# A change to a kernel

A Trainium2 kernel in raw Bass. Each change is traced through the code before it is run; then its result is given, and at the end why.

## The inputs

The reference program's inputs, by name, type and shape:

~~~text
x: float32 [8, 512, 512]
ctx_1024: float32 [8, 77, 512]
L0_ffn_w1: float32 [2048, 512]
L0_ffn_b1: float32 [2048]
L0_ffn_w2: float32 [512, 2048]
L0_ffn_b2: float32 [512]
~~~

## The kernel

This version passes the check below. Parts that the changes do not touch are left out, as marked.

~~~python
import concourse.bass as bass
from concourse import mybir
from concourse.alu_op_type import AluOpType as ALU
from contextlib import ExitStack
ACT = mybir.ActivationFunctionType
AX = mybir.AxisListType.X
F32 = mybir.dt.float32
BF16 = mybir.dt.bfloat16
P = 128
B, S, D = 8, 512, 512
T = 77
FF = 2048
Q = S // P
K = D // P
NF = FF // P
NT = B * Q
BIG = 1.0e30
EPS_LN = 1.0e-5
EPS_Q = 1.0e-8
MAGIC = 12582912.0
TWO23 = 8388608.0
C = P // B
CW = S // C + 1
SK = T + C - 1
RW = CW + 1
LAST = S - 1 - (C - 1) * CW
PAD = C * CW
DIAG = 40.0
OUT = 128.0
def constants(np):
    p = np.arange(P)
    c = RW - np.arange(RW, dtype=np.float32)
    step = np.eye(P) + np.where((p[:, None] // C == p[None, :] // C) & (p[:, None] == p[None, :] + 1), 1 / OUT, 0)
    first = np.where(p % C == 0, 0, BIG)
    begin = np.where(p % C == C - 1, RW - 1 - LAST, 0)
    return {
        "identity": np.eye(P, dtype=np.float32),
        "walk_step": step.astype(np.float32),
# ... lines 39 to 44 stand in the diff
            return stack.enter_context(nc.sbuf_tensor(name, shape, dt))
        def sem(name):
            return stack.enter_context(nc.semaphore(name))
        big = sb("big", [P, 4 * NF * S])
        xq_store = sb("xq_store", [P, NF * S])
        w1q_store = sb("w1q_store", [P, 2 * Q * S])
        w2q_store = sb("w2q_store", [P, 2 * Q * S])
        ctx_rows = sb("ctx_rows", [P, B, D])
        ybuf = sb("ybuf", [P, 4, 512])
        ident = sb("ident", [P, P])
        identb = sb("identb", [P, P], BF16)
# ... lines 56 to 71 stand in the diff
        aff = sb("aff", [P, 6, NF])
        qrow = sb("qrow", [1, 8])
        qsc = sb("qsc", [P, 2, 2])
        onesr = sb("onesr", [1, P])
        hmax = sb("hmax", [P, B * 4])
        x2_dram = nc.dram_tensor("x2_dram", (B, P, Q, D), F32, kind="Internal").ap()
        h_dram = nc.dram_tensor("h_dram", (4, P, NF * S), F32, kind="Internal").ap()
        cost_dram = nc.dram_tensor("cost_dram", (B, C * (SK + 1) * CW), F32, kind="Internal").ap()
        s2_dram = nc.dram_tensor("s2_dram", (K, P), F32, kind="Internal").ap()
        half = 2 * NF * S
        X = big[:, 0:half].rearrange("p (b q d) -> p b q d", b=B, q=Q)
        Y2T = big[:, half:2 * half].rearrange("p (b k s) -> p b k s", b=B, k=K)
        H = big[:, :].rearrange("p (n f s) -> p n f s", n=4, f=NF)
        o = half
        R = big[:, o:o + (SK + 2) * RW]
        o += (SK + 2) * RW
        M = big[:, o:o + SK * RW]
        o += SK * RW
        COST = big[:, o:o + SK * CW]
        o += SK * CW
        L = big[:, o:o + SK * RW]
        o += SK * RW
        F = big[:, o:o + SK * RW]
        o += SK * RW
        assert o <= 2 * half
        ctxT = F[:, 0:K * B * T].rearrange("p (k n) -> p k n", k=K)
        dist = [z[:, 0:4 * PAD].rearrange("p (n s) -> p n s", n=4) for z in (R, M)]
        bbw = R[:, 4 * PAD:4 * PAD + 2 * Q * T].rearrange("p (n q i) -> p n q i", n=2, q=Q)
        tail = big[:, 2 * half - 2048:2 * half]
        spans = [tail[0:T, 264 * n:264 * n + 264].bitcast(BF16) for n in range(2)]
        path = [tail[0:T, 528 + 528 * n:528 + 528 * n + PAD] for n in range(2)]
        RAW = xq_store[:, :].rearrange("p (n s) -> p n s", n=NF)
        XQ = xq_store[:, :].bitcast(BF16).rearrange("p (b k s) -> p b k s", b=B, k=K)
        HQ = xq_store[:, :].bitcast(BF16).rearrange("p (n f s) -> p n f s", n=2, f=NF)
        Y = w1q_store[:, :].rearrange("p (n q d) -> p n q d", n=2, q=Q)
        YT = w2q_store[:, :].rearrange("p (n k s) -> p n k s", n=2, k=K)
        W1 = w1q_store[:, :].bitcast(BF16).rearrange("p (k f) -> p k f", k=K)
        W2 = w2q_store[:, :].bitcast(BF16).rearrange("p (f d) -> p f d", f=NF)
        XB = w1q_store[:, :].rearrange("p (n q d) -> p n q d", n=2, q=Q)
        s2row = ctx_rows[:, 0, :]
        b2row = ctx_rows[:, 1, :]
        brow = [ctx_rows[:, 2 + n, :] for n in range(6)]
# ... lines 114 to 119 stand in the diff
        s_raw = [sem(f"s_raw{n}") for n in range(3)]
        s_zero = sem("s_zero")
        s_gz = sem("s_gz")
        s_gw = [sem(f"s_gw{n}") for n in range(2)]
        s_cost = sem("s_cost")
        s_tiny = sem("s_tiny")
        s_wmax = sem("s_wmax")
        s_ctp = sem("s_ctp")
        s_ctc = sem("s_ctc")
        s_var = sem("s_var")
        s_sd = sem("s_sd")
        s_y = sem("s_y")
        s_ytp = sem("s_ytp")
        s_ytc = sem("s_ytc")
        s_bb = sem("s_bb")
        s_d = sem("s_d")
        s_d2 = sem("s_d2")
        s_s0 = sem("s_s0")
        s_rc = sem("s_rc")
        s_c = sem("s_c")
        s_v = sem("s_v")
        s_wt = sem("s_wt")
        s_wq = sem("s_wq")
        s_wtp = sem("s_wtp")
        s_wtc = sem("s_wtc")
        s_dp = sem("s_dp")
# ... lines 146 to 151 left out
        s_ex = sem("s_ex")
        s_x2 = sem("s_x2")
        s_nb = sem("s_nb")
        s_y2 = sem("s_y2")
# ... lines 156 to 176 left out
        s_o = sem("s_o")
        s_sum = sem("s_sum")
        s_out = [sem(f"s_out{n}") for n in range(2)]
        s_s2w = sem("s_s2w")
        s_s2r = sem("s_s2r")
        s_b1 = sem("s_b1")
        s_rows = sem("s_rows")
        block = stack.enter_context(nc.Block())
        x_v = x.rearrange("b (q p) d -> b p q d", p=P)
        out_v = out.rearrange("b (q p) d -> b p q d", p=P)
        w1_v = w1.rearrange("(n p) d -> p n d", p=P)
        w2_v = w2.rearrange("(n p) (h f) -> p n h f", p=P, h=4)
# ... lines 189 to 205 stand in the diff
            sp.wait_ge(s_zero, 1)
            for b in range(B):
                sp.dma_start(cost_dram[b, 0:C * SK * CW].rearrange("(c t) -> c t", c=C),
                             COST[C * b:C * b + C, :]).then_inc(s_gz, 16)
            sp.dma_start(cost_dram[:, C * SK * CW:].rearrange("b (o n) -> (b o) n", o=1),
                         COST[0:B, 0:C * CW]).then_inc(s_gz, 16)
            sp.wait_ge(s_gz, 16 * (B + 1))
            for b in range(B):
                sp.wait_ge(s_c, b + 1)
                skewed = cost_dram[b].rearrange("(c z) -> c z", c=C)[:, 0:T * CW]
                sp.dma_start(skewed.rearrange("c (i j) -> i c j", j=CW),
                             dist[b % 2][0:T, 3, :].rearrange("i (c j) -> i c j", j=CW)).then_inc(s_gw[b % 2], 16)
            for n in range(2):
                sp.wait_ge(s_gw[n], 16 * B // 2)
            for b in range(B):
                sp.dma_start(COST[C * b:C * b + C, :],
                             cost_dram[b, 0:C * SK * CW].rearrange("(c t) -> c t", c=C)).then_inc(s_cost, 16)
            sp.wait_ge(s_wq, NF)
            sp.dma_start(RAW.rearrange("p (n h) s -> p n h s", n=4), w2_v).then_inc(s_raw[2], 16)
            for b in range(B):
                sp.wait_ge(s_x2, (b + 1) * Q)
                sp.dma_start(x2_dram[b], X[:, b, :, :]).then_inc(s_spill, 16)
            sp.wait_ge(s_s2w, 16)
            sp.wait_ge(s_ex, B * Q)
            sp.dma_start(s2row, s2_dram.rearrange("n (o p) -> o (n p)", o=1).broadcast_to([P, D])).then_inc(s_s2r, 16)
            sp.dma_start(brow[0], b2.rearrange("(o n) -> o n", o=1).broadcast_to([P, D])).then_inc(s_s2r, 16)
            for n in range(4):
                for g in range(4):
                    sp.wait_ge(s_h, n * NF + 4 * g + 4)
                    sp.dma_start(h_dram[n, :, g * 2048:g * 2048 + 2048],
                                 H[:, n, 4 * g:4 * g + 4, :]).then_inc(s_hsp[n], 16)
            for i in range(B):
                if i == 0:
                    sp.wait_ge(s_spill, 16 * B)
                    sp.wait_ge(s_l1, B * NF)
# ... lines 241 to 257 left out
        @block.gpsimd
        def _(pool):
            g = nc.gpsimd
            g.memset(COST, 0.0).then_inc(s_zero, 1)
            g.memset(tiny[:, :], 1e-30).then_inc(s_tiny, 1)
            g.memset(onesr[:, :], 1.0).then_inc(s_tiny, 1)
            g.memset(magic[:, :], MAGIC).then_inc(s_tiny, 1)
            for n in range(2):
                g.memset(dist[n][0:T, 3, S:PAD], BIG).then_inc(s_tiny, 1)
            pool.wait_ge(s_const, 64)
            g.tensor_copy(identb[:, :], ident[:, :]).then_inc(s_tiny, 1)
            g.tensor_copy(walk[:, :], ybuf[:, 0, 0:P]).then_inc(s_tiny, 1)
# ... lines 270 to 287 stand in the diff
                    pool.wait_ge(s_ex, Q * (b - 1))
                g.tensor_tensor(path[b % 2], spans[0], spans[1], ALU.mult).then_inc(s_path, 1)
            pool.wait_ge(s_rows, 1)
            for i in range(B):
                pool.wait_ge(s_xb[i % 2], 16 * (i // 2 + 1))
                for q in range(Q):
                    g.tensor_tensor(XB[:, i % 2, q, :], XB[:, i % 2, q, :], b2row, ALU.add).then_inc(s_xbb, 1)
                for q in range(Q):
                    n = i * Q + q
                    pool.wait_ge(s_xbb, n + 1)
                    pool.wait_ge(s_o, n + 1)
                    g.tensor_tensor(XB[:, i % 2, q, :], XB[:, i % 2, q, :], ybuf[:, q, :], ALU.add).then_inc(s_sum, 1)
        @block.scalar
        def _(act):
            a = nc.scalar
            ID = ACT.Identity
            for n in range(2 * K):
# ... lines 305 to 313 stand in the diff
                if b >= 2:
                    act.wait_ge(s_c, b - 1)
                a.activation(t[:, 0, 0:S], bank[4 + b % 2][0:T, :], ACT.Relu, bias=aa[0:T, b:b + 1],
# ... lines 317 to 342 stand in the diff
                m = n - 2
                if m >= 0:
                    act.wait_ge(s_wtp, m + 1)
                    src = bank[m % 2][:, 0:256].bitcast(BF16).rearrange("p (k f) -> p k f", k=4)
                    if m < NF:
                        dst = W1[:, :, m * P:m * P + P]
                    else:
                        dt_, h = (m - NF) // 4, (m - NF) % 4
                        dst = W2[:, 4 * h:4 * h + 4, dt_ * P:dt_ * P + P]
# ... lines 352 to 366 stand in the diff
            def tokens_up(b):
                a.activation(Y2T[:, b, :, :], Y2T[:, b, :, :], ID, bias=magic[:, :],
                             scale=qsc[:, 0, 1:2]).then_inc(s_xt, 1)
            act.wait_ge(s_qs, 1)
            act.wait_ge(s_y2c, B * K)
            for b in range(B):
                tokens_up(b)
            act.wait_ge(s_aff, 1)
            act.wait_ge(s_spill, 16 * B)
            for n in range(B):
                if n == 2:
                    act.wait_ge(s_xq, B)
                for f in range(NF):
                    if n >= 4 and f == 0:
                        act.wait_ge(s_hsp[n - 4], 64)
                    act.wait_ge(s_l1, n * NF + f + 1)
                    if n >= 4 and f % 4 == 0:
                        act.wait_ge(s_hm, (n - 4) * 4 + f // 4 + 1)
                    a.activation(H[:, n % 4, f, :], bank[f % 8][:, :], ACT.Relu, bias=aff[:, 1, f:f + 1],
                                 scale=aff[:, 0, f:f + 1]).then_inc(s_h, 1)
            act.wait_ge(s_qs, 2)
            for i in range(B):
                for g in range(4):
                    if i >= 4:
                        act.wait_ge(s_hre[i - 4], 64)
                    a.activation(H[:, i % 4, 4 * g:4 * g + 4, :], H[:, i % 4, 4 * g:4 * g + 4, :], ID,
                                 bias=magic[:, :], scale=qsc[:, 1, 1:2]).then_inc(s_ht, 1)
        @block.vector
        def _(dve):
            v = nc.vector
            chain = [0]
            def link(ins):
# ... lines 399 to 466 stand in the diff
            for n in range(2):
# ... lines 468 to 475 stand in the diff
            for t in range(SK):
# ... lines 477 to 514 stand in the diff
            link(v.tensor_scalar(wcodes[:, 1, :], wcodes[:, 0, :], DIAG + 0.5, -DIAG, ALU.is_ge, ALU.mult))
            link(v.tensor_tensor(wcodes[:, 2, :], wcodes[:, 0, :], wcodes[:, 1, :], ALU.add))
            link(v.tensor_scalar(wcodes[:, 1, :], walked[:, :], DIAG + 0.5, -DIAG - 1, ALU.is_ge, ALU.mult))
            v.tensor_tensor(wcodes[:, 3, :], walked[:, :], wcodes[:, 1, :], ALU.add).then_inc(s_dsk, 1)
            dve.wait_ge(s_dskp, 1)
            link(v.tensor_copy(span[0:T, :, :], bank[7][0:T, 0:2 * P].rearrange("p (n c) -> p n c", n=2)))
            def on_path(b):
                c3 = codes[0:T, 1:RW].unsqueeze(1).broadcast_to([T, C, CW])
                sp3 = span[0:T, :, :].rearrange("p n (c b) -> p n b c", b=B)
                if b >= 1:
                    dve.wait_ge(s_path, b)
                for n, op in ((0, ALU.is_ge), (1, ALU.is_le)):
                    ins = v.tensor_tensor(spans[n].rearrange("p (c j) -> p c j", c=C), c3,
# ... lines 528 to 550 stand in the diff
                link(v.tensor_reduce(qrow[:, 0:1], bank[7][0:1, 0:P], AX, ALU.max))
                link(v.tensor_scalar(qrow[:, 1:2], qrow[:, 0:1], EPS_Q, 1.0 / 255.0, ALU.max, ALU.mult))
                v.reciprocal(qrow[:, 2:3], qrow[:, 1:2]).then_inc(s_qr, 1)
                dve.wait_ge(s_qb, n + 1)
                v.tensor_copy(qsc[:, n, :], bank[6][:, 0:2]).then_inc(s_qs, 1)
                dve.wait_ge(s_qs, n + 1)
            def on_grid(dst, bias, scale, t):
                link(v.reciprocal(t[0], scale))
                link(v.tensor_tensor(t[0], bias, t[0], ALU.mult))
                link(v.scalar_tensor_tensor(out=t[1], in0=t[0], scalar=-1.0, in1=t[0], op0=ALU.mult, op1=ALU.max))
                link(v.tensor_scalar(t[2], t[1], TWO23, TWO23, ALU.add, ALU.subtract))
                link(v.tensor_tensor(t[3], t[1], t[2], ALU.subtract))
                link(v.scalar_tensor_tensor(out=t[3], in0=t[1], scalar=TWO23, in1=t[3], op0=ALU.is_ge, op1=ALU.mult))
                link(v.tensor_tensor(t[2], t[2], t[3], ALU.add))
                link(v.tensor_scalar(t[0], t[0], 0.0, 2.0, ALU.is_ge, ALU.mult))
                link(v.scalar_tensor_tensor(out=t[2], in0=t[0], scalar=-1.0, in1=t[2], op0=ALU.add, op1=ALU.mult))
                v.tensor_tensor(dst, t[2], scale, ALU.mult).then_inc(s_aff if dst is not b2row else s_rows, 1)
            step_size(0, ymax[:, 0:NT])
            def tokens_down(b):
                dve.wait_ge(s_xt, b + 1)
                v.tensor_scalar(XQ[:, b, :, :], Y2T[:, b, :, :], MAGIC, 0.0, ALU.subtract, ALU.max).then_inc(s_xq, 1)
            dve.wait_ge(s_wtp, 2 * NF)
            tokens_down(0)
            link(v.tensor_scalar(aff[:, 0, :], wsc[:, 1, 0:NF], qsc[:, 0, 0:1], None, ALU.mult))
# ... lines 575 to 578 left out
            for n in range(B * 4):
                dve.wait_ge(s_h, 4 * n + 4)
                tb, g = n // 4, n % 4
                v.tensor_reduce(hmax[:, n:n + 1], H[:, tb % 4, 4 * g:4 * g + 4, :].rearrange("p f s -> p (f s)"), AX,
# ... lines 583 to 586 left out
            def hidden(i):
                for g in range(4):
# ... lines 589 to 591 left out
                    v.tensor_scalar(HQ[:, i % 2, 4 * g:4 * g + 4, :], H[:, i % 4, 4 * g:4 * g + 4, :], MAGIC, 255.0,
                                    ALU.subtract, ALU.min).then_inc(s_hq, 1)
            hidden(0)
            link(v.tensor_scalar(s2row, s2row, qsc[:, 1, 0:1], None, ALU.mult))
            on_grid(b2row, brow[0], s2row, brow[1:5])
            for i in range(B):
                if i + 1 < B:
                    hidden(i + 1)
                for q in range(Q):
# ... lines 601 to 604 left out
                    v.tensor_tensor(ybuf[:, q, :], bank[n % 4][:, :], s2row, ALU.mult).then_inc(s_o, 1)
        @block.tensor
        def _(pe):
            t = nc.tensor
            pe.wait_ge(s_ctx, 16)
            pe.wait_ge(s_const, 64)
            for n in range(2 * K):
# ... lines 612 to 614 left out
                for j in range(4):
                    last = t.transpose(bank[n % 4][:, T * j:T * j + T],
                                       ctx_rows[0:T, 4 * h + j, k * P:k * P + P], ident[0:T, 0:T])
                last.then_inc(s_ctp, 1)
            def turn(b):
                for k in range(K):
                    if b == 0 and k == 0:
                        pe.wait_ge(s_ctc, 2 * K)
                    if b >= 1:
                        pe.wait_ge(s_ytc, (b - 1) * K + k + 1)
                    for q in range(Q):
                        if k == 0:
                            pe.wait_ge(s_y, b * Q + q + 1)
                        last = t.transpose(bank[k][:, q * P:q * P + P], Y[:, b % 2, q, k * P:k * P + P], ident[:, :])
                    last.then_inc(s_ytp, 1)
            def distances(b):
                d = bank[4 + b % 2][0:T, :]
# ... lines 632 to 638 stand in the diff
                    last = t.matmul(d[:, q * P:q * P + P], bbw[:, b % 2, q, :], ident[:, :], start=False,
                                    stop=(q == Q - 1))
                last.then_inc(s_d, 1)
            for b in range(B):
                turn(b)
# ... lines 644 to 663 stand in the diff
                    last = t.matmul(bank[7][0:T, n * P + c * B:n * P + c * B + B], wcodes[:, 2 + n, c:c + T],
                                    identb[:, c:c + C * (B - 1) + 1:C], start=True, stop=True)
            last.then_inc(s_dskp, 1)
            def gather(b):
                pe.wait_ge(s_path, b + 1)
                for q in range(Q):
                    n = b * Q + q
                    if n == 0:
                        pe.wait_ge(s_d2, B)
                    if n >= 2:
                        pe.wait_ge(s_x2, n - 1)
                    t.matmul(bank[4 + n % 4][:, :], path[b % 2][:, q * P:q * P + P], ctx_rows[0:T, b, :],
                             start=True, stop=True).then_inc(s_ex, 1)
            def turn2(b):
                for k in range(K):
                    if b == 0 and k == 0:
                        pe.wait_ge(s_wtc, 2 * NF)
                    if b >= 1:
                        pe.wait_ge(s_y2c, (b - 1) * K + k + 1)
                    for q in range(Q):
                        if k == 0:
                            pe.wait_ge(s_y2, b * Q + q + 1)
                        last = t.transpose(bank[k][:, q * P:q * P + P], ybuf[:, q, k * P:k * P + P], ident[:, :])
                    last.then_inc(s_y2p, 1)
# ... lines 688 to 692 left out
            def spread(n):
                pe.wait_ge(s_mx, n + 1)
                t.transpose(bank[7][0:1, 0:P], ymax[:, NT + n:NT + n + 1], ident[:, :]).then_inc(s_mxp, 1)
                pe.wait_ge(s_qr, n + 1)
                t.matmul(bank[6][:, 0:2], onesr[:, :], qrow[:, 1:3], start=True, stop=True).then_inc(s_qb, 1)
            pe.wait_ge(s_x2, B * Q)
            spread(0)
            pe.wait_ge(s_qs, 1)
            pe.wait_ge(s_y2c, B * K)
            for b in range(B):
                pe.wait_ge(s_xq, b + 1)
                for f in range(NF):
                    n = b * NF + f
                    if n >= 8:
                        pe.wait_ge(s_h, n - 7)
                    for k in range(K):
                        last = t.matmul(bank[f % 8][:, :], W1[:, k, f * P:f * P + P], XQ[:, b, k, :],
                                        start=(k == 0), stop=(k == K - 1))
                    last.then_inc(s_l1, 1)
            pe.wait_ge(s_h, B * NF)
            spread(1)
            for i in range(B):
                for q in range(Q):
# ... lines 716 to 718 left out
                    for f in range(NF):
                        if q == 0 and f % 4 == 0:
                            pe.wait_ge(s_hq, 4 * i + f // 4 + 1)
                        last = t.matmul(bank[n % 4][:, :], HQ[:, i % 2, f, q * P:q * P + P], W2[:, f, :],
                                        start=(f == 0), stop=(f == NF - 1))
                    last.then_inc(s_l2, 1)
_INS = ["x", "ctx_1024", "L0_ffn_w1", "L0_ffn_b1", "L0_ffn_w2", "L0_ffn_b2"]
def kernel(**inputs):
# ... lines 727 to 737 left out
    out = nc.dram_tensor("out_0", (B, S, D), F32, kind="ExternalOutput").ap()
# ... lines 739 to 741 left out
~~~

## The check

Each version is built for the chip and then run in the instruction-level simulator with its race detector on. The run must end, and the outputs must be finite and agree with the reference within bounds. A version can fail by a data race, a semaphore race, a deadlock, NaN or inf, wrong values, a read of memory that it has not written, or a refusal by the build. The simulator fills memory that was never written with NaN and refuses most reads of bytes that still belong to an earlier tile.

## Change 1, to the kernel above

~~~diff
--- before.py
+++ after.py
@@ -39,6 +39,9 @@
         "codes": np.broadcast_to(np.concatenate([c, c + DIAG]), (P, 2 * RW)).astype(np.float32).copy(),
         "ends": np.stack([first, begin], 1).astype(np.float32),
     }
+WB = 8
+RECIP_BITS = float(0x7EF311C3)
+I32 = mybir.dt.int32
 def build(nc, x, ctx_in, w1, b1, w2, b2, identity, walk_step, codes_in, ends_in, out):
     with ExitStack() as stack:
         def sb(name, shape, dt=F32):
@@ -56,16 +59,17 @@
         walk = sb("walk", [P, P], BF16)
         codes = sb("codes", [P, 2 * RW])
         ends = sb("ends", [P, 2])
-        stats = sb("stats", [P, Q, 6])
-        mv = sb("mv", [P, Q, 2])
-        small = sb("small", [P, 8, Q])
+        stats = sb("stats", [P, 2, Q, 6])
+        mv = sb("mv", [P, 2, Q, 2])
+        small = sb("small", [P, 2, 7, Q])
         aa = sb("aa", [P, B])
         tiny = sb("tiny", [P, 1])
         magic = sb("magic", [P, 1])
         walked = sb("walked", [P, SK], BF16)
         wcodes = sb("wcodes", [P, 4, SK], BF16)
         span = sb("span", [P, 2, P])
-        rmax = sb("rmax", [P, Q])
+        rmax = sb("rmax", [P, 2, Q])
+        part = sb("part", [P, 8])
         ymax = sb("ymax", [P, NT + 4])
         wsc = sb("wsc", [P, 3, 20])
         bcol = sb("bcol", [P, NF])
@@ -114,6 +118,13 @@
         wqb = ybuf[:, :, :].rearrange("p n s -> p (n s)").bitcast(BF16).rearrange("p (n s) -> p n s", n=8)
         bank = [stack.enter_context(nc.psum_tensor(f"bank{n}", [P, 512], F32)) for n in range(8)]
         s_dve = sem("s_dve")
+        s_way = sem("s_way")
+        s_w2m = sem("s_w2m")
+        s_small = sem("s_small")
+        s_stat = sem("s_stat")
+        s_aa = sem("s_aa")
+        s_sq = sem("s_sq")
+        s_e = sem("s_e")
         s_const = sem("s_const")
         s_ctx = sem("s_ctx")
         s_x = [sem(f"s_xin{b}") for b in range(B)]
@@ -189,17 +200,17 @@
         order = [4, 5, 6, 7, 0, 1, 2, 3]
         @block.sync
         def _(sp):
-            sp.dma_start(ctx_rows[0:T, :, :], ctx_in.rearrange("b i d -> i b d")).then_inc(s_ctx, 16)
+            sp.dma_start(X[:, 0, :, :], x_v[0]).then_inc(s_x[0], 16)
             for dst, src in ((ident[:, :], identity), (ybuf[:, 0, 0:P], walk_step), (codes[:, :], codes_in),
                              (ends[:, :], ends_in)):
                 sp.dma_start(dst, src).then_inc(s_const, 16)
-            sp.dma_start(X[:, 0, :, :], x_v[0]).then_inc(s_x[0], 16)
-            sp.dma_start(RAW.rearrange("p (n h) s -> p n h s", n=4), w2_v).then_inc(s_raw[0], 16)
-            for b in range(1, 4):
+            sp.dma_start(ctx_rows[0:T, :, :], ctx_in.rearrange("b i d -> i b d")).then_inc(s_ctx, 16)
+            for b in range(1, 3):
                 sp.dma_start(X[:, b, :, :], x_v[b]).then_inc(s_x[b], 16)
-            sp.wait_ge(s_wmax, 1)
-            sp.dma_start(RAW, w1_v).then_inc(s_raw[1], 16)
-            for b in range(4, B):
+            for n in range(2):
+                sp.dma_start(RAW[:, 8 * n:8 * n + 8, :], w1_v[:, 8 * n:8 * n + 8, :]).then_inc(s_raw[n], 16)
+                sp.dma_start(X[:, 3 + n, :, :], x_v[3 + n]).then_inc(s_x[3 + n], 16)
+            for b in range(5, B):
                 sp.dma_start(X[:, b, :, :], x_v[b]).then_inc(s_x[b], 16)
             with nc.allow_non_contiguous_dma(reason="2048 words, off the critical path"):
                 sp.dma_start(bcol[:, :], b1.rearrange("(n p) -> p n", p=P)).then_inc(s_b1, 16)
@@ -270,18 +281,17 @@
             pool.wait_ge(s_tiny, 7)
             for b in range(B):
                 t = dist[b % 2][0:T]
+                pool.wait_ge(s_sq, b + 1)
+                g.tensor_tensor(t[:, 2, 0:S], t[:, 0, 0:S], t[:, 2, 0:S], ALU.subtract).then_inc(s_v, 1)
+                pool.wait_ge(s_v, b + 1)
                 pool.wait_ge(s_rc, b + 1)
-                g.tensor_tensor(t[:, 2, 0:S], t[:, 0, 0:S], t[:, 2, 0:S], ALU.mult).then_inc(s_v, 1)
-                pool.wait_ge(s_v, b + 1)
-                if b >= 2:
-                    pool.wait_ge(s_gw[b % 2], 16 * (b // 2))
-                g.tensor_tensor(t[:, 3, 0:S], t[:, 1, 0:S], t[:, 2, 0:S], ALU.add).then_inc(s_c, 1)
+                g.tensor_tensor(t[:, 2, 0:S], t[:, 2, 0:S], t[:, 3, 0:S], ALU.mult).then_inc(s_e, 1)
             for n in range(2 * NF):
                 pool.wait_ge(s_wt, n + 1)
                 if n >= 8:
                     pool.wait_ge(s_wtp, n - 7)
-                g.tensor_scalar(wqb[:, n % 8, :], RAW[:, n % NF, :], MAGIC, 127.0, ALU.subtract,
-                                ALU.min).then_inc(s_wq, 1)
+                g.tensor_scalar(wqb[:, n % 8, :], RAW[:, n % NF, :], -MAGIC, 1.0, ALU.add,
+                                ALU.mult).then_inc(s_wq, 1)
             for b in range(B):
                 pool.wait_ge(s_ab, b + 1)
                 if b >= 2:
@@ -305,9 +315,9 @@
                 act.wait_ge(s_ctp, n + 1)
                 k, h = n // 2, n % 2
                 a.activation(ctxT[:, k, 4 * T * h:4 * T * h + 4 * T], bank[n % 4][:, 0:4 * T], ID).then_inc(s_ctc, 1)
-            def roots(b):
-                act.wait_ge(s_var, b + 1)
-                a.activation(small[:, 1, :], small[:, 0, :], ACT.Sqrt).then_inc(s_sd, 1)
+            def root(n, wait):
+                act.wait_ge(s_var, wait)
+                a.activation(small[:, n % 2, 1, :], small[:, n % 2, 0, :], ACT.Sqrt).then_inc(s_sd, 1)
             def costs(b):
                 t = dist[b % 2][0:T]
                 act.wait_ge(s_d, b + 1)
@@ -317,26 +327,34 @@
                              scale=-2.0).then_inc(s_d2, 1)
                 act.wait_ge(s_d2, b + 1)
                 a.activation(t[:, 1, 0:S], t[:, 0, 0:S], ACT.Sqrt, bias=tiny[0:T, :]).then_inc(s_s0, 1)
+                act.wait_ge(s_s0, b + 1)
+                a.activation(t[:, 2, 0:S], t[:, 1, 0:S], ACT.Square).then_inc(s_sq, 1)
             act.wait_ge(s_tiny, 7)
-            act.wait_ge(s_bb, B)
-            roots(0)
+            root(0, 1)
+            for b in range(B):
+                if b >= 2:
+                    act.wait_ge(s_aa, b - 1)
+                a.activation(ybuf[0:T, 1 + b % 2, :], ctx_rows[0:T, b, :], ACT.Square,
+                             accum_out=aa[0:T, b:b + 1]).then_inc(s_aa, 1)
+            act.wait_ge(s_aa, B)
+            root(1, 2)
             for b in range(B):
                 if b >= 2:
                     act.wait_ge(s_d, b - 1)
                 for k in range(K):
                     act.wait_ge(s_ytp, b * K + k + 1)
                     a.activation(YT[:, b % 2, k, :], bank[k][:, :], ID).then_inc(s_ytc, 1)
-                if b + 1 < B:
-                    roots(b + 1)
                 if b >= 1:
                     costs(b - 1)
+                if b + 2 < B:
+                    root(b, b + 3)
             costs(B - 1)
             for n in range(2 * NF + 2):
                 if n < 2 * NF:
                     if n == 0:
-                        act.wait_ge(s_wmax, 3)
-                    if n == NF:
-                        act.wait_ge(s_raw[2], 16)
+                        act.wait_ge(s_wmax, 1)
+                    if n >= NF and n % 4 == 0:
+                        act.wait_ge(s_wmax, 2 + (n - NF) // 4)
                     col = n if n < NF else NF + (n - NF) // 4
                     a.activation(RAW[:, n % NF, :], RAW[:, n % NF, :], ID, bias=magic[:, :],
                                  scale=wsc[:, 2, col:col + 1]).then_inc(s_wt, 1)
@@ -352,15 +370,16 @@
                     a.activation(dst, src, ID).then_inc(s_wtc, 1)
             with nc.allow_non_contiguous_dma(reason="512 words, off the critical path"):
                 act.dma_start(s2_dram.rearrange("n p -> p n"), wsc[:, 1, NF:NF + 4]).then_inc(s_s2w, 16)
-            for b in range(B):
-                act.wait_ge(s_var, B + b + 1)
-                a.activation(small[:, 1, :], small[:, 0, :], ACT.Sqrt).then_inc(s_sd, 1)
+            root(0, B + 1)
+            for b in range(B):
                 act.wait_ge(s_nb, b + 1)
                 if b >= 1:
                     act.wait_ge(s_y2p, K * b)
                 for q in range(Q):
-                    a.activation(ybuf[:, q, :], X[:, b, q, :], ID, bias=small[:, 6, q:q + 1],
-                                 scale=small[:, 5, q:q + 1]).then_inc(s_y2, 1)
+                    a.activation(ybuf[:, q, :], X[:, b, q, :], ID, bias=small[:, b % 2, 6, q:q + 1],
+                                 scale=small[:, b % 2, 5, q:q + 1]).then_inc(s_y2, 1)
+                if b + 1 < B:
+                    root(b + 1, B + b + 2)
                 for k in range(K):
                     act.wait_ge(s_y2p, b * K + k + 1)
                     a.activation(Y2T[:, b, k, :], bank[k][:, :], ID).then_inc(s_y2c, 1)
@@ -399,68 +418,91 @@
                 chain[0] += 1
                 ins.then_inc(s_dve, 1)
                 dve.wait_ge(s_dve, chain[0])
-            def scales(at, n):
-                link(v.tensor_scalar(wsc[:, 1, at:at + n], wsc[:, 0, at:at + n], EPS_Q, 1.0 / 127.0, ALU.max, ALU.mult))
-                v.reciprocal(wsc[:, 2, at:at + n], wsc[:, 1, at:at + n]).then_inc(s_wmax, 1)
-            def moments(b, src, last):
-                for q in range(Q):
-                    v.bn_stats(stats[:, q, :], src[:, q, :]).then_inc(s_dve, 1)
-                chain[0] += Q
-                dve.wait_ge(s_dve, chain[0])
-                for q in range(Q):
-                    v.bn_aggr(mv[:, q, :], stats[:, q, :]).then_inc(s_dve, 1)
-                chain[0] += Q
-                dve.wait_ge(s_dve, chain[0])
-                v.tensor_scalar(small[:, 0, :], mv[:, :, 1], EPS_LN, None, ALU.add).then_inc(s_var, 1)
-                dve.wait_ge(s_sd, last)
-                link(v.reciprocal(small[:, 2, :], small[:, 1, :]))
-                link(v.tensor_tensor(small[:, 3, :], small[:, 2, :], small[:, 2, :], ALU.mult))
-                link(v.tensor_tensor(small[:, 3, :], small[:, 3, :], small[:, 0, :], ALU.mult))
-                link(v.tensor_scalar(small[:, 3, :], small[:, 3, :], -0.5, 1.5, ALU.mult, ALU.add))
-            dve.wait_ge(s_ctx, 16)
-            for b in range(B):
-                if b >= 2:
-                    dve.wait_ge(s_bb, b - 1)
-                v.tensor_tensor_reduce(dist[0][0:T, b % 2, 0:S], ctx_rows[0:T, b, :], ctx_rows[0:T, b, :], 1.0, 0.0,
-                                       ALU.mult, ALU.add, aa[0:T, b:b + 1]).then_inc(s_bb, 1)
-            def weights_max(n):
-                dve.wait_ge(s_raw[n], 16)
+            smalls = [0]
+            def small_done(ins):
+                smalls[0] += 1
+                ins.then_inc(s_small, 1)
+            def after_small():
+                dve.wait_ge(s_small, smalls[0])
+            def one_bn(b, q, src, base):
+                v.bn_stats(stats[:, b % 2, q, :], src).then_inc(s_stat, 1)
+            def rsqrt_step(b, n):
+                m = small[:, b % 2]
+                after_small()
                 if n == 0:
-                    link(v.tensor_reduce(wsc[:, 0, NF:NF + 4], RAW.rearrange("p (n h) s -> p n (h s)", n=4), AX,
-                                         ALU.max, apply_absolute_value=True))
-                    scales(NF, 4)
+                    small_done(v.reciprocal(m[:, 2, :], m[:, 1, :]))
+                elif n == 1:
+                    small_done(v.tensor_tensor(m[:, 3, :], m[:, 2, :], m[:, 2, :], ALU.mult))
+                elif n == 2:
+                    small_done(v.tensor_tensor(m[:, 3, :], m[:, 3, :], m[:, 0, :], ALU.mult))
+                elif n == 3:
+                    small_done(v.tensor_scalar(m[:, 3, :], m[:, 3, :], -0.5, 1.5, ALU.mult, ALU.add))
                 else:
-                    link(v.tensor_reduce(wsc[:, 0, 0:NF], RAW, AX, ALU.max, apply_absolute_value=True))
-                    scales(0, NF)
-            def after_costs(b):
-                t = dist[b % 2][0:T]
-                dve.wait_ge(s_s0, b + 1)
-                v.reciprocal(t[:, 2, 0:S], t[:, 1, 0:S]).then_inc(s_rc, 1)
-            for b in range(B):
-                dve.wait_ge(s_x[b], 16)
-                moments(b, X[:, b, :, :], b + 1)
-                link(v.tensor_tensor(small[:, 5, :], small[:, 2, :], small[:, 3, :], ALU.mult))
-                link(v.tensor_tensor(small[:, 4, :], small[:, 5, :], small[:, 5, :], ALU.mult))
-                link(v.tensor_tensor(small[:, 4, :], small[:, 4, :], mv[:, :, 1], ALU.mult))
-                if b >= 2:
-                    dve.wait_ge(s_d, b - 1)
-                v.tensor_scalar(bbw[:, b % 2, :, :], small[:, 4, :].unsqueeze(2).broadcast_to([P, Q, T]), -0.5 * D,
-                                None, ALU.mult).then_inc(s_bb, 1)
-                if b >= 2:
-                    dve.wait_ge(s_ytp, K * (b - 1))
-                for q in range(Q):
-                    v.tensor_scalar(Y[:, b % 2, q, :], X[:, b, q, :], mv[:, q, 0:1], small[:, 5, q:q + 1],
-                                    ALU.subtract, ALU.mult).then_inc(s_y, 1)
-                dve.wait_ge(s_y, Q * (b + 1))
-                if b == 1:
-                    weights_max(0)
-                if b == 5:
-                    weights_max(1)
-                if b >= 2:
-                    after_costs(b - 2)
-            after_costs(B - 2)
-            after_costs(B - 1)
-            v.memset(wsc[:, 0, 0:1], 0.0).then_inc(s_wmax, 1)
+                    small_done(v.tensor_tensor(m[:, 5, :], m[:, 2, :], m[:, 3, :], ALU.mult))
+            def variance(b, n):
+                dve.wait_ge(s_stat, n)
+                for q in range(Q):
+                    v.bn_aggr(mv[:, b % 2, q, :], stats[:, b % 2, q, :]).then_inc(s_small, 1)
+                smalls[0] += Q
+                after_small()
+                v.tensor_scalar(small[:, b % 2, 0, :], mv[:, b % 2, :, 1], EPS_LN, None, ALU.add).then_inc(s_var, 1)
+            def w1_max(n):
+                if n % 8 == 0:
+                    dve.wait_ge(s_raw[n // 8], 16)
+                v.tensor_reduce(wsc[:, 0, n:n + 1], RAW[:, n, :], AX, ALU.max,
+                                apply_absolute_value=True).then_inc(s_dve, 1)
+                chain[0] += 1
+            for b in range(B + 4):
+                p = b - 1
+                if b < B:
+                    dve.wait_ge(s_x[b], 16)
+                for q in range(Q):
+                    if b < B:
+                        v.bn_stats(stats[:, b % 2, q, :], X[:, b, q, :]).then_inc(s_stat, 1)
+                    if 0 <= p < B:
+                        if q == 0:
+                            dve.wait_ge(s_sd, p + 1)
+                        rsqrt_step(p, q)
+                if 0 <= p < B:
+                    rsqrt_step(p, 4)
+                    m = small[:, p % 2]
+                    after_small()
+                    small_done(v.tensor_tensor(m[:, 4, :], m[:, 5, :], m[:, 5, :], ALU.mult))
+                if b < B:
+                    variance(b, Q * (b + 1))
+                if 0 <= p < B:
+                    if p >= 2:
+                        dve.wait_ge(s_ytp, K * (p - 1))
+                    for q in range(Q):
+                        v.tensor_scalar(Y[:, p % 2, q, :], X[:, p, q, :], mv[:, p % 2, q, 0:1], m[:, 5, q:q + 1],
+                                        ALU.subtract, ALU.mult).then_inc(s_y, 1)
+                    after_small()
+                    small_done(v.tensor_tensor(m[:, 4, :], m[:, 4, :], mv[:, p % 2, :, 1], ALU.mult))
+                if b - 3 >= 0 and b - 3 < B:
+                    n = b - 3
+                    t = dist[n % 2][0:T]
+                    dve.wait_ge(s_s0, n + 1)
+                    if n >= 2:
+                        dve.wait_ge(s_gw[n % 2], 16 * (n // 2))
+                    v.tensor_scalar(t[:, 3, 0:S].bitcast(I32), t[:, 1, 0:S].bitcast(I32), -1.0, RECIP_BITS, ALU.mult,
+                                    ALU.add).then_inc(s_rc, 1)
+                if 3 <= b < 11:
+                    w1_max(2 * (b - 3))
+                if 0 <= p < B:
+                    after_small()
+                    if p >= 2:
+                        dve.wait_ge(s_d, p - 1)
+                    v.tensor_scalar(bbw[:, p % 2, :, :], m[:, 4, :].unsqueeze(2).broadcast_to([P, Q, T]), -0.5 * D,
+                                    None, ALU.mult).then_inc(s_bb, 1)
+                if 3 <= b < 11:
+                    w1_max(2 * (b - 3) + 1)
+                if b - 3 >= 0 and b - 3 < B:
+                    dve.wait_ge(s_e, n + 1)
+                    v.scalar_tensor_tensor(out=t[:, 3, 0:S], in0=t[:, 1, 0:S], scalar=2.0, in1=t[:, 2, 0:S],
+                                           op0=ALU.mult, op1=ALU.add).then_inc(s_c, 1)
+            dve.wait_ge(s_dve, chain[0])
+            link(v.tensor_scalar(wsc[:, 1, 0:NF], wsc[:, 0, 0:NF], EPS_Q, 1.0 / 127.0, ALU.max, ALU.mult))
+            v.reciprocal(wsc[:, 2, 0:NF], wsc[:, 1, 0:NF]).then_inc(s_wmax, 1)
             def row(t, a, n):
                 return R[:, t * RW + a:t * RW + a + n]
             left = [C * (i // C) + (i % C - 1) % C for i in range(32)]
@@ -468,8 +510,11 @@
                 dve.wait_ge(s_gw[n], 16 * B // 2)
             link(v.memset(R[:, 0:2 * RW], BIG))
             link(v.tensor_copy(R[:, 0:1], ends[:, 0:1]))
-            v.memset(L, 0.0).then_inc(s_dve, 1)
-            v.memset(F, OUT).then_inc(s_dve, 1)
+            R3 = R.rearrange("p (t j) -> p t j", j=RW)
+            L3 = L.rearrange("p (t j) -> p t j", j=RW)
+            F3 = F.rearrange("p (t j) -> p t j", j=RW)
+            v.memset(L3[:, :, 0:1], 0.0).then_inc(s_dve, 1)
+            v.memset(F3[:, :, 0:1], OUT).then_inc(s_dve, 1)
             chain[0] += 2
             v.tensor_tensor(M[:, 0:CW], row(0, 1, CW), row(0, 0, CW), ALU.min).then_inc(s_dp, 1)
             dve.wait_ge(s_cost, 16 * B)
@@ -477,38 +522,74 @@
                 dve.wait_ge(s_dp, 1 + 3 * t)
                 v.tensor_tensor_scan(row(t + 1, 1, CW), M[:, t * CW:t * CW + CW], COST[:, t * CW:t * CW + CW],
                                      row(t + 1, 0, 1), ALU.min, ALU.add).then_inc(s_dp, 1)
+                v.tensor_tensor(F3[:, t, 1:RW], row(t, 0, CW), row(t, 1, CW), ALU.is_le).then_inc(s_dve, 1)
                 dve.wait_ge(s_dp, 2 + 3 * t)
                 if t + 1 < SK:
                     v.tensor_tensor(M[:, (t + 1) * CW:(t + 2) * CW], row(t + 1, 1, CW), row(t + 1, 0, CW),
                                     ALU.min).then_inc(s_dp, 1)
                     v.stream_shuffle(row(t + 2, 0, 1), row(t + 1, CW, 1), left).then_inc(s_dp, 1)
-            dve.wait_ge(s_dp, 2 + 3 * (SK - 1))
+                v.tensor_tensor(L3[:, t, 1:RW], row(t + 1, 0, CW), M[:, t * CW:t * CW + CW],
+                                ALU.is_lt).then_inc(s_dve, 1)
+            chain[0] += 2 * SK
             dve.wait_ge(s_dve, chain[0])
-            R3 = R.rearrange("p (t j) -> p t j", j=RW)
-            M3 = M[:, 0:SK * CW].rearrange("p (t j) -> p t j", j=CW)
-            L3 = L.rearrange("p (t j) -> p t j", j=RW)
-            F3 = F.rearrange("p (t j) -> p t j", j=RW)
-            v.tensor_tensor(L3[:, :, 1:RW], R3[:, 1:SK + 1, 0:CW], M3, ALU.is_lt).then_inc(s_dve, 1)
-            v.tensor_tensor(F3[:, :, 1:RW], R3[:, 0:SK, 0:CW], R3[:, 0:SK, 1:RW], ALU.is_le).then_inc(s_dve, 1)
-            chain[0] += 2
-            dve.wait_ge(s_dve, chain[0])
-            link(v.scalar_tensor_tensor(out=F3[:, :, 1:RW], in0=F3[:, :, 1:RW], scalar=DIAG + 1,
-                                        in1=codes[:, 1:RW].unsqueeze(1).broadcast_to([P, SK, CW]),
-                                        op0=ALU.mult, op1=ALU.add))
-            link(v.scalar_tensor_tensor(out=F3[:, :, 1:RW], in0=L3[:, :, 1:RW], scalar=0.0, in1=F3[:, :, 1:RW],
-                                        op0=ALU.is_equal, op1=ALU.mult))
-            link(v.tensor_tensor_scan(M, L, F, OUT, ALU.mult, ALU.add))
             N3 = M.rearrange("p (t j) -> p t j", j=RW)
+            def way_on(k, n):
+                e = SK - k * WB
+                a = max(e - WB, 0)
+                if e <= 0:
+                    return
+                if n == 0:
+                    v.scalar_tensor_tensor(out=F3[:, a:e, 1:RW], in0=F3[:, a:e, 1:RW], scalar=DIAG + 1,
+                                           in1=codes[:, 1:RW].unsqueeze(1).broadcast_to([P, e - a, CW]),
+                                           op0=ALU.mult, op1=ALU.add).then_inc(s_way, 1)
+                elif n == 1:
+                    dve.wait_ge(s_way, 3 * k + 1)
+                    v.scalar_tensor_tensor(out=F3[:, a:e, 1:RW], in0=L3[:, a:e, 1:RW], scalar=0.0,
+                                           in1=F3[:, a:e, 1:RW], op0=ALU.is_equal, op1=ALU.mult).then_inc(s_way, 1)
+                else:
+                    dve.wait_ge(s_way, 3 * k + 2)
+                    v.tensor_tensor_scan(M[:, a * RW:e * RW], L[:, a * RW:e * RW], F[:, a * RW:e * RW], OUT,
+                                         ALU.mult, ALU.add).then_inc(s_way, 1)
+            def w2_max(j):
+                n, i = j // 11, j % 11
+                if n >= K:
+                    return
+                col = wsc[:, :, NF + n:NF + n + 1]
+                if j == 0:
+                    dve.wait_ge(s_raw[2], 16)
+                if i < 8:
+                    if i == 0 and n:
+                        dve.wait_ge(s_w2m, 10 * n)
+                    v.tensor_reduce(part[:, i:i + 1], RAW[:, 4 * n + i // 2, 256 * (i % 2):256 * (i % 2) + 256], AX,
+                                    ALU.max, apply_absolute_value=True).then_inc(s_w2m, 1)
+                elif i == 8:
+                    dve.wait_ge(s_w2m, 10 * n + 8)
+                    v.tensor_reduce(col[:, 0, :], part[:, :], AX, ALU.max).then_inc(s_w2m, 1)
+                elif i == 9:
+                    dve.wait_ge(s_w2m, 10 * n + 9)
+                    v.tensor_scalar(col[:, 1, :], col[:, 0, :], EPS_Q, 1.0 / 127.0, ALU.max,
+                                    ALU.mult).then_inc(s_w2m, 1)
+                else:
+                    dve.wait_ge(s_w2m, 10 * n + 10)
+                    v.reciprocal(col[:, 2, :], col[:, 1, :]).then_inc(s_wmax, 1)
+            for n in range(3):
+                way_on(0, n)
             both = codes[:, :].rearrange("p (n j) -> p n j", n=2)
-            junk = F[:, 0:2 * RW].rearrange("p (n j) -> p n j", n=2)
+            junk = COST[:, 0:2 * RW].rearrange("p (n j) -> p n j", n=2)
             for n in range(SK):
                 t = SK - 1 - n
                 if n:
                     dve.wait_ge(s_step, n)
+                if n % WB == 0:
+                    dve.wait_ge(s_way, 3 * (n // WB) + 3)
                 at = ends[:, 1:2] if n == 0 else bank[6][:, t:t + 1]
                 v.scalar_tensor_tensor(out=junk, in0=both, scalar=at,
                                        in1=N3[:, t, :].unsqueeze(1).broadcast_to([P, 2, RW]), op0=ALU.is_equal,
                                        op1=ALU.mult, accum_out=walked[:, t:t + 1]).then_inc(s_look, 1)
+                if n % WB < 3:
+                    way_on(n // WB + 1, n % WB)
+                else:
+                    w2_max((WB - 3) * (n // WB) + n % WB - 3)
             dve.wait_ge(s_look, SK)
             link(v.tensor_copy(wcodes[:, 0, SK - 1:SK], ends[:, 1:2]))
             link(v.tensor_copy(wcodes[:, 0, 0:SK - 1], bank[6][:, 0:SK - 1]))
@@ -528,23 +609,41 @@
                                           sp3[:, n, b, :].unsqueeze(2).broadcast_to([T, C, CW]), op)
                 ins.then_inc(s_ab, 1)
             on_path(0)
-            for b in range(B):
-                if b + 1 < B:
-                    on_path(b + 1)
+            on_path(1)
+            for b in range(B + 1):
+                p = b - 1
+                m = small[:, p % 2]
+                if b >= 2:
+                    dve.wait_ge(s_y2, Q * (b - 1))
                 for q in range(Q):
                     n = b * Q + q
-                    dve.wait_ge(s_ex, n + 1)
-                    v.tensor_tensor_reduce(X[:, b, q, :], bank[4 + n % 4][:, :], X[:, b, q, :], 1.0, -3.0e38, ALU.add,
-                                           ALU.max, rmax[:, q:q + 1]).then_inc(s_x2, 1)
-                dve.wait_ge(s_x2, Q * (b + 1))
-                if b >= 1:
-                    dve.wait_ge(s_y2, Q * b)
-                moments(b, X[:, b, :, :], B + b + 1)
-                link(v.tensor_tensor(small[:, 5, :], small[:, 2, :], small[:, 3, :], ALU.mult))
-                v.scalar_tensor_tensor(out=small[:, 6, :], in0=mv[:, :, 0], scalar=-1.0, in1=small[:, 5, :],
-                                       op0=ALU.mult, op1=ALU.mult).then_inc(s_nb, 1)
-                link(v.tensor_tensor(small[:, 4, :], rmax[:, :], mv[:, :, 0], ALU.subtract))
-                link(v.tensor_tensor(ymax[:, b * Q:b * Q + Q], small[:, 4, :], small[:, 5, :], ALU.mult))
+                    if b < B:
+                        dve.wait_ge(s_ex, n + 1)
+                        v.tensor_tensor_reduce(X[:, b, q, :], bank[4 + n % 4][:, :], X[:, b, q, :], 1.0, -3.0e38,
+                                               ALU.add, ALU.max, rmax[:, b % 2, q:q + 1]).then_inc(s_x2, 1)
+                    if p >= 0:
+                        if q == 0:
+                            dve.wait_ge(s_sd, B + p + 1)
+                        rsqrt_step(p, q)
+                for q in range(Q):
+                    if b < B:
+                        dve.wait_ge(s_x2, b * Q + q + 1)
+                        v.bn_stats(stats[:, b % 2, q, :], X[:, b, q, :]).then_inc(s_stat, 1)
+                    if p >= 0 and q == 0:
+                        rsqrt_step(p, 4)
+                    elif p >= 0 and q == 1:
+                        after_small()
+                        v.scalar_tensor_tensor(out=m[:, 6, :], in0=mv[:, p % 2, :, 0], scalar=-1.0, in1=m[:, 5, :],
+                                               op0=ALU.mult, op1=ALU.mult).then_inc(s_nb, 1)
+                        small_done(v.tensor_tensor(m[:, 4, :], rmax[:, p % 2, :], mv[:, p % 2, :, 0], ALU.subtract))
+                    elif p >= 0 and q == 2:
+                        after_small()
+                        small_done(v.tensor_tensor(ymax[:, p * Q:p * Q + Q], m[:, 4, :], m[:, 5, :], ALU.mult))
+                if b < B:
+                    variance(b, Q * (B + b + 1))
+                if b + 2 < B:
+                    on_path(b + 2)
+            after_small()
             def step_size(n, src):
                 v.tensor_reduce(ymax[:, NT + n:NT + n + 1], src, AX, ALU.max).then_inc(s_mx, 1)
                 dve.wait_ge(s_mxp, n + 1)
@@ -632,7 +731,7 @@
                 pe.wait_ge(s_ytc, (b + 1) * K)
                 if b >= 2:
                     pe.wait_ge(s_d2, b - 1)
-                pe.wait_ge(s_bb, B + b + 1)
+                pe.wait_ge(s_bb, b + 1)
                 for k in range(K):
                     t.matmul(d, ctxT[:, k, b * T:b * T + T], YT[:, b % 2, k, :], start=(k == 0), stop=False)
                 for q in range(Q):
@@ -644,20 +743,28 @@
                 if b >= 1:
                     distances(b - 1)
             distances(B - 1)
-            for n in range(2 * NF):
-                pe.wait_ge(s_wq, n + 1)
-                if n == 0:
-                    pe.wait_ge(s_ytc, B * K)
-                if n >= 2:
-                    pe.wait_ge(s_wtc, n - 1)
-                dst = bank[n % 2][:, 0:256].bitcast(BF16)
+            def turn_weights(n, k):
+                if k == 0:
+                    pe.wait_ge(s_wq, n + 1)
+                    if n == 0:
+                        pe.wait_ge(s_ytc, B * K)
+                    if n >= 2:
+                        pe.wait_ge(s_wtc, n - 1)
+                ins = t.transpose(bank[n % 2][:, 64 * k:64 * k + 64].bitcast(BF16), wqb[:, n % 8, k * P:k * P + P],
+                                  identb[:, :])
+                if k == 3:
+                    ins.then_inc(s_wtp, 1)
+            for n in range(NF):
                 for k in range(4):
-                    last = t.transpose(dst[:, k * P:k * P + P], wqb[:, n % 8, k * P:k * P + P], identb[:, :])
-                last.then_inc(s_wtp, 1)
+                    turn_weights(n, k)
             for n in range(SK - 1):
                 c = SK - 1 - n
                 pe.wait_ge(s_look, n + 1)
                 t.matmul(bank[6][:, c - 1:c], walk[:, :], walked[:, c:c + 1], start=True, stop=True).then_inc(s_step, 1)
+                if n >= 31:
+                    turn_weights(NF + (n - 31) // 4, (n - 31) % 4)
+            for j in range(SK - 1 - 31, 4 * NF):
+                turn_weights(NF + j // 4, j % 4)
             pe.wait_ge(s_dsk, 1)
             for n in range(2):
                 for c in range(C):
~~~

### Trace

1. Hunks in order.
 - New constants WB, RECIP_BITS and I32.
 - stats, mv, small and rmax get two slots; part [P, 8] is new; seven semaphores are new.
 - SP loads x first, then w1 in two halves (s_raw[0], s_raw[1]).
 - Pool: (d − s²)·r replaces d·(1/s); the weight codes lose min 127.
 - ACT: Square of ctx into ybuf with accum_out aa; Square of s; roots moved; new s_wmax thresholds.
 - DVE: the first loop is skewed over B + 4 trips; F3 and L3 are filled inside the DP; the way scan is cut into chunks; w2 maxima sit inside the walk; layer norm 2 is skewed.
 - PE: s_bb threshold b + 1; w2 transposes sit inside the walk.

2. Space. The large buffers are 131072 + 32768 + 16384 + 16384 + 16384 + 8192 = 221184 bytes. The small ones now add to 5352, giving 226536 against 229376 active. Growth is 272 bytes. The Trainium skill's SBUF page also names a 16 KiB descriptor scratch, but the earlier 226264 bytes exceeded that figure too, so that reserve cannot be what binds here.

3. Are w1 and w2 in RAW before use? `w1_max(n)` waits s_raw[0] at n = 0 and s_raw[1] at n = 8; b = 3..10 gives n = 0..15. The w2 DMA waits `s_wq, NF`, after Pool has read all 16 w1 slices, and ACT and DVE finished with them before that. The first w2 read waits `s_raw[2], 16`.

4. aa. ACT squares ctx_rows after its s_ctp waits, and PE waited s_ctx first. The dump goes to ybuf rows 1 and 2, reused after `s_aa, b - 1`. Row 0 holds walk_step and is untouched. wqb overlays these rows, but Pool writes it only after s_wt, which ACT issues after `s_aa, B`. aa is read as bias after the same wait.

5. Cost arithmetic. Before: s + d/s. Now: 2s + (d − s²)·r. The seed r comes from `-1.0` times the bits plus 0x7EF311C3. The Vector page says the ALU is fp32, so bits near 10^9 lose about 6 low bits, small beside the seed's roughly 5% error. That error multiplies only d − s², which is at the rounding scale of Sqrt. The result stays within normal fp32 rounding.

6. dist planes. DVE writes t3 after s_s0 and `s_gw[n % 2], 16 * (n // 2)`, so for n = 2 the first DMA has left. Pool takes t0 and t2 after s_sq, then t3 after s_rc, and raises s_e. DVE overwrites t3 after s_e and raises s_c. ACT rewrites t0 for b after s_c ≥ b − 1, which implies all readers of plane b − 2. No gap here.

7. Does the skewed loop lock?
 - b = 1 needs s_sd 1 from root(0, 1), with s_var 1 set at b = 0.
 - b = 2 needs s_sd 2, from root(1, 2).
 - b = 3 needs s_sd 3: ACT trip 0 reaches root(0, 3) after turn(0), and s_var 3 came at b = 2. The same trip needs s_s0 1: ACT trip 1 needs turn(1), whose Y(1) was made at b = 2, and distances(0), whose s_bb 1 came at b = 1.
 - b = 5 needs s_sd 5: root(2, 5) follows costs(1), satisfied by Y(2) from b = 3.
 - b = 10 handles n = 7: costs(7) needs s_c 6, from b = 9. Every wait points backwards.

8. DVE write-after-read on mv and m5. `Y` reads mv[:, p % 2] and m[:, 5], and the old `s_y` wait is gone. At b = 3, bn_aggr rewrites mv slot 1, last read by Y(1) at b = 2. Between them come the m4 product raising s_small, issued after Y(1), and the `after_small()` calls at b = 3 that wait for it. The PSUM page calls the Vector queue strict FIFO, so that later completion covers Y(1). The bbw read of m4 is likewise followed by waited small ops. RAW pairs: m5 and m4 have after_small between; m0 goes through s_var and s_sd; stats through s_stat at Q·(b + 1).

9. DP. F3 at t reads row t, complete by `s_dp, 1 + 3 * t`; L3 reads row t + 1 and M block t after `2 + 3 * t`. M's blocks are distinct by t. The way scan rewrites M only after `s_dve, chain[0]`, counting 2 memsets and 2·SK compares. Columns 1..33 of every row are written and column 0 is memset, so no byte of L or F is unwritten.

10. Way chunks. SK = 92, WB = 8: k = 0 covers rows 84..91, k = 11 covers 0..3, k = 12 returns. Column 0 has L = 0 and F = OUT, so each row resets and chunk cuts change nothing. At n = 8 the wait is 6, and two chunks have issued; at n = 88 it is 36, with twelve. junk now lies in COST, whose last scan read is already waited for.

11. w2 in the walk. j = 5·(n // 8) + n % 8 − 3 covers 0..43 by n = 70. Each group raises s_w2m 10 times, matching waits 10n + 8, + 9, + 10. s_wmax becomes 2, 3, 4, 5 at n = 19, 36, 53, 70.
 - PE reaches weights 16, 20, 24, 28 at n = 31, 47, 63, 79, each later.
 - At j = 0 (n = 3) DVE needs s_wq 16. PE turns 0..15 before the walk; turn 15 needs s_wtc 14, and ACT has copied m = 13 on its trip 15, before it blocks on s_wmax 2.
 - PE's 60 interleaved transposes plus range(60, 64) make 64.
 - Transposes use banks 0 and 1, the walk uses bank 6, so DVE and ACT reads do not meet them.

12. Weight codes without min: max·recip is 127 to within rounding, and MAGIC rounds it to 127.

13. Layer norm 2. nb(b) is now issued in trip b + 1, after ttr(b + 1) waits for gather(b + 1). PE must therefore issue gather(b + 1) before turn2(b). The lines setting that order (688 to 692) are left out. Were gather(b) followed directly by turn2(b), it would lock; the printed lines do not show this. Otherwise on_path(b + 2) needs path(b + 1), needing gather(b − 1), already consumed. `s_y2, Q * (b - 1)` frees m5 and m6 before slot reuse, and rmax is slotted by parity.

14. Weighing. No printed line gives a certain fault. The riskiest new access is bn_aggr over mv after the removed s_y wait, closed by `after_small()` on a later op of the same FIFO queue. The residual doubts are the unseen gather order and the int32 arithmetic form. The forecast is a pass.

Verdict before the run: it passes the check (chance of passing: 77 in 100).

### Result

The version passed the check.

## Why change 1 passed

A near version deadlocked:

~~~text
DeadlockException: Deadlock detected!
simulate(): machine quiescent with 23 timeline(s) still parked — deadlock:
  core 0 I-108: parked on SemWait { wait: SyncWait { sync_type: semaphore, id: 154, ant_name: Some("s_x2"), wait_mode: sem_ge_imm, wait_value: Some(4), wait_reg: None }, receive_overhead_ns: 0 }
  core 0 I-2427: parked on SemWait { wait: SyncWait { sync_type: semaphore, id: 148, ant_name: Some("s_step"), wait_mode: sem_ge_imm, wait_value: Some(45), wait_reg: None }, receive_overhead_ns: 7 }
[cut]
~~~

From that version to this one:

~~~diff
--- before.py
+++ after.py
@@ -762,7 +762,8 @@
                 pe.wait_ge(s_look, n + 1)
                 t.matmul(bank[6][:, c - 1:c], walk[:, :], walked[:, c:c + 1], start=True, stop=True).then_inc(s_step, 1)
-                for j in range(2 * (n - 27), 2 * (n - 27) + 2):
-                    if 0 <= j < 4 * NF:
-                        turn_weights(NF + j // 4, j % 4)
+                if n >= 31:
+                    turn_weights(NF + (n - 31) // 4, (n - 31) % 4)
+            for j in range(SK - 1 - 31, 4 * NF):
+                turn_weights(NF + j // 4, j % 4)
             pe.wait_ge(s_dsk, 1)
             for n in range(2):
~~~

The tightest place is the walk, where PE waits on weight codes between steps that DVE needs. The Trainium skill's page "PSUM — Partial Sum Buffer" says that MATMULs start and complete in program order, and the transposes and walk steps here share PE's one stream, so a blocked `turn_weights` also holds back every later `s_step` increment. The rule that decides the case is in the code: a tile's `s_wq` wait must not need a DVE step later than the last one PE has released.

`w2_max` raises `s_wmax` to 2, 3, 4, 5 at DVE steps 19, 36, 53, 70. `if n >= 31:` with `NF + (n - 31) // 4` puts tiles 16, 20, 24, 28 at PE steps 31, 47, 63, 79, each later.

The near version issued two transposes per step from 27, so tile 24 began at PE step 43. That tile waits `s_wq` 25, which needs ACT's `s_wmax` 4 from DVE step 53. PE had raised `s_step` only to 44, so DVE stopped at step 45. The message prints exactly that wait: `s_step` with `wait_value: Some(45)`. The `s_x2` wait at 4 is downstream. Tile 20, at PE step 35, still got through: `s_step` 36 was already raised, so DVE could run step 36.

The trace in hindsight. The forecast was right. Step 11 decided it: "PE reaches weights 16, 20, 24, 28 at n = 31, 47, 63, 79, each later" recounts correctly against 19, 36, 53, 70. Step 7 is false at "costs(7) needs s_c 6, from b = 9": the sixth `s_c` comes from n = 5, and `n = b - 3` gives b = 8; its conclusion stands. Step 8 is inexact at "last read by Y(1)": the m4 product issued after Y(1) reads `mv[:, p % 2, :, 1]` and is the last reader of that slot; it raises `s_small`, which `after_small()` waits for, so the conclusion stands. Step 11's last sentence gives a wrong reason for ACT, which does read banks 0 and 1 through `src = bank[m % 2]`; the `s_wtp` and `s_wtc` waits keep its copies apart from the transposes. Step 13 left the order of gather and `turn2` open because those lines are left out; the pass settles that the order does not lock. The pass also settles step 5's int32 seed in the simulator only; its behaviour on a chip is not run.

To carry over. When transposes are interleaved into a two-engine walk on an in-order PE queue, tabulate for each tile the PE step that first waits for it and the DVE step that releases its scale. The wait must not need a DVE step beyond the last one already released.
